# Gated cross-attention blocks with experts and a quantised feed-forward

A Trainium2 kernel in raw Bass, and a series of changes to it. Each change is traced through the code, then its result is given.

The kernel keeps 2048 tokens of width 256 in `m.x` and runs stages that normalise them, attend, pass them through eight experts and through a quantised feed-forward, all but the normalising ones adding a gated result back into `m.x`. In `stage_norm` vector computes statistics and normalised rows, scalar takes square roots, and the tensor engine transposes tiles into PSUM slots, from which scalar and vector make a high and a low half. In `stage_attention` the tensor engine projects and multiplies, scalar takes exponentials, vector finds maxima and reciprocals, gpsimd splits weights and adds sums, and sync moves operands; the head groups run in a loop whose last trip is peeled. Counting semaphores order the engines: a producer's instruction increments one and each consumer waits for a count, including waits by an engine on its own earlier instructions. Ring buffers and PSUM banks are reused after such a wait.

## The inputs

The reference program's inputs, by name, type and shape:

~~~text
x: float32 [1, 2048, 256]
ctx_1024: float32 [1, 1601, 256]
mask_BxS2_bk0: bool [1, 1601]
g_xattn: float32 [2]
g_ffn: float32 [2]
L0_xattn_g1: float32 [256]
L0_xattn_b1: float32 [256]
L0_xattn_g2: float32 [256]
L0_xattn_b2: float32 [256]
L0_xattn_Wq: float32 [256, 1024]
L0_xattn_Wkv: float32 [256, 2048]
L0_xattn_Wout: float32 [1024, 256]
L0_ffn_router_w: float32 [256, 8]
L0_ffn_router_b: float32 [8]
L0_ffn_W1: float32 [8, 256, 128]
L0_ffn_b1: float32 [8, 128]
L0_ffn_W2: float32 [8, 128, 256]
L0_ffn_b2: float32 [8, 256]
L1_xattn_Wq: float32 [256, 256]
L1_xattn_bq: float32 [256]
L1_xattn_Wk: float32 [256, 256]
L1_xattn_bk: float32 [256]
L1_xattn_Wv: float32 [256, 256]
L1_xattn_bv: float32 [256]
L1_xattn_Wo: float32 [256, 256]
L1_xattn_bo: float32 [256]
L1_ffn_w_gate: float32 [1024, 256]
L1_ffn_w_up: float32 [1024, 256]
L1_ffn_w_down: float32 [256, 1024]
~~~

## The kernel

This version passes the check below. Parts that the changes do not touch are left out, as marked.

~~~python
import concourse.bass as bass
from concourse import mybir
from contextlib import ExitStack
FP32 = mybir.dt.float32
FP16 = mybir.dt.float16
BF16 = mybir.dt.bfloat16
ALU = mybir.AluOpType
ACT = mybir.ActivationFunctionType
AX = mybir.AxisListType
P = 128
D = 256
DC = D // P
TOK = 2048
NX = TOK // P
CTX = 1601
NCT = -(-CTX // P)
CTXP = NCT * P
CTX_LAST = CTX - (NCT - 1) * P
QB = 512
NU = TOK // QB
HALF = P // 2
EPS = 1e-5
WSCALE = 16.0
MASKED = -1e30
RY = 3
AHEAD = 2
NEXT_AT = NU - AHEAD
LATE = 5
NE, EF = 8, 128
FF = 1024
ROUND = 1.5 * 2.0 ** 23
# ... lines 32 to 36 left out
class Semaphores:
    def __init__(self, nc, tag):
        self.nc, self.tag, self.all = nc, tag, []
    def __call__(self, name):
        self.all.append(self.nc.alloc_semaphore(f"{self.tag}_{name}"))
# ... lines 42 to 50 left out
def allocate(nc, ctx):
    m = Memory()
    def sb(name, shape, dt=FP32):
        return ctx.enter_context(nc.sbuf_tensor(name, shape, dt))
# ... lines 55 to 61 left out
    m.slot = [ctx.enter_context(nc.psum_tensor(f"slot{n}", [P, 1024], FP32)) for n in range(2)]
    m.bank = [ctx.enter_context(nc.psum_tensor(f"bank{n}", [P, 512], FP32)) for n in range(2)]
    m.wide = ctx.enter_context(nc.psum_tensor("wide", [P, 1024], FP32))
    return m
def stage_setup(nc, m, x_in, gates_in):
    with Semaphores(nc, "setup") as sem, ExitStack() as ctx:
        gates = ctx.enter_context(nc.sbuf_tensor("gates_raw", [P, 4], FP32))
# ... lines 69 to 73 left out
        def _(sp):
            sp.dma_start(gates[:, :], gates_in[0:1, :].broadcast_to([P, 4])).then_inc(gates_sem, 16)
            sp.dma_start(m.x[:, :, :], x_in.rearrange("(t p) d -> p t d", p=P)).then_inc(x_in_sem, 16)
            sp.wait_ge(x_in_sem, 16)
        @block.gpsimd
        def _(pool):
            nc.gpsimd.memset(m.ident[:, :], 0.0).then_inc(zeroed, 1)
            pool.wait_ge(zeroed, 1)
            nc.gpsimd.affine_select(out=m.ident[:, :], in_=m.ident[:, :], compare_op=ALU.not_equal, fill=1.0,
                                    base=0, pattern=[[-1, P]], channel_multiplier=1)
        @block.scalar
        def _(act):
            act.wait_ge(gates_sem, 16)
            nc.scalar.activation(m.tg[:, :], gates[:, :], ACT.Tanh)
def stage_norm(nc, m, tag, src, nt, hi=None, lo=None, norms=1, affine=None, load=None, rows=None):
    groups = [list(range(a, min(a + 4, nt))) for a in range(0, nt, 4)] if rows is None else []
    with Semaphores(nc, tag) as sem, ExitStack() as ctx:
        def sb(name, shape, dt=FP32):
            return ctx.enter_context(nc.sbuf_tensor(f"{tag}_{name}", shape, dt))
        stats = sb("stats", [P, nt, 6])
        mv = sb("mv", [P, nt, 2])
        std = sb("std", [P, nt])
        rstd = sb("rstd", [P, nt])
        var2 = sb("var2", [P, nt])
        eps = sb("eps", [P, 1])
        xn = sb("xn", [P, nt, D]) if rows is None else rows
        y = sb("y", [P, 2, 512])
        gb = sb("gb", [P, 2, DC])
        loaded, gb_loaded = sem("loaded"), sem("gb_loaded")
        padded, eps_set, stats_done = sem("padded"), sem("eps_set"), sem("stats_done")
        var2_done = sem("var2_done")
        aggregated, std_done, rstd_done, normed = sem("aggregated"), sem("std_done"), sem("rstd_done"), sem("normed")
        turned, y_ready, hi_done, lo_done = sem("turned"), sem("y_ready"), sem("hi_done"), sem("lo_done")
        block = ctx.enter_context(nc.Block())
# ... lines 108 to 111 left out
        def _(sp):
            if load is not None:
                full = (nt - 1) * P
                sp.dma_start(src[:, 0:nt - 1, :], load[0:full, :].rearrange("(t p) d -> p t d", p=P)).then_inc(loaded, 16)
                sp.wait_ge(padded, 1)
                sp.dma_start(src[0:CTX_LAST, nt - 1, :], load[full:full + CTX_LAST, :]).then_inc(loaded, 16)
            if affine is not None:
                sp.dma_start(gb[:, :, :], affine).then_inc(gb_loaded, 16)
        @block.vector
        def _(dve):
            nc.vector.memset(eps[:, :], EPS).then_inc(eps_set, 1)
            if load is not None:
                nc.vector.memset(src[:, nt - 1, :], 0.0).then_inc(padded, 1)
                dve.wait_ge(loaded, 16 * n_load)
            for t in range(nt):
                nc.vector.bn_stats(stats[:, t, :], src[:, t, :]).then_inc(stats_done, 1)
            for t in range(nt):
                dve.wait_ge(stats_done, t + 1)
                nc.vector.bn_aggr(mv[:, t, :], stats[:, t, :]).then_inc(aggregated, 1)
            dve.wait_ge(std_done, 1)
            nc.vector.reciprocal(rstd[:, :], std[:, :]).then_inc(rstd_done, 1)
            dve.wait_ge(rstd_done, 1)
            dve.wait_ge(aggregated, nt)
            if norms == 2:
                nc.vector.tensor_tensor(var2[:, :], mv[:, :, 1], rstd[:, :], ALU.mult).then_inc(rstd_done, 1)
                dve.wait_ge(rstd_done, 2)
                nc.vector.tensor_tensor(var2[:, :], var2[:, :], rstd[:, :], ALU.mult).then_inc(var2_done, 1)
                dve.wait_ge(std_done, 2)
                nc.vector.reciprocal(var2[:, :], std[:, :]).then_inc(rstd_done, 1)
                dve.wait_ge(rstd_done, 3)
                nc.vector.tensor_tensor(rstd[:, :], rstd[:, :], var2[:, :], ALU.mult).then_inc(rstd_done, 1)
                dve.wait_ge(rstd_done, 4)
            for t in range(nt):
                nc.vector.tensor_scalar(xn[:, t, :], src[:, t, :], mv[:, t, 0:1], rstd[:, t:t + 1],
                                        ALU.subtract, ALU.mult).then_inc(normed, 1)
            for g, tiles in enumerate(groups):
                w = len(tiles) * P
                for c in range(DC):
                    n = g * DC + c
                    dve.wait_ge(hi_done, n + 1)
                    nc.vector.tensor_tensor(lo[:, c, g * 512:g * 512 + w], y[:, n % 2, 0:w],
                                            hi[:, c, g * 512:g * 512 + w], ALU.subtract).then_inc(lo_done, 1)
        @block.scalar
        def _(act):
            act.wait_ge(eps_set, 1)
            act.wait_ge(aggregated, nt)
            nc.scalar.activation(std[:, :], mv[:, :, 1], ACT.Sqrt, bias=eps[:, 0:1]).then_inc(std_done, 1)
            if norms == 2:
                act.wait_ge(var2_done, 1)
                nc.scalar.activation(std[:, :], var2[:, :], ACT.Sqrt, bias=eps[:, 0:1]).then_inc(std_done, 1)
            if affine is not None:
                act.wait_ge(gb_loaded, 16)
            for g, tiles in enumerate(groups):
                w = len(tiles) * P
                for c in range(DC):
                    n = g * DC + c
                    act.wait_ge(turned, n + 1)
                    if n >= 2:
                        act.wait_ge(lo_done, n - 1)
                    if affine is None:
                        nc.scalar.activation(y[:, n % 2, 0:w], m.slot[n % 2][:, 0:w], ACT.Copy).then_inc(y_ready, 1)
                    else:
                        nc.scalar.activation(y[:, n % 2, 0:w], m.slot[n % 2][:, 0:w], ACT.Identity,
                                             bias=gb[:, 1, c:c + 1], scale=gb[:, 0, c:c + 1]).then_inc(y_ready, 1)
                    act.wait_ge(y_ready, n + 1)
                    nc.scalar.activation(hi[:, c, g * 512:g * 512 + w], y[:, n % 2, 0:w], ACT.Copy).then_inc(hi_done, 1)
        @block.tensor
        def _(pe):
            for g, tiles in enumerate(groups):
                pe.wait_ge(normed, tiles[-1] + 1)
                for c in range(DC):
                    n = g * DC + c
                    if n >= 2:
                        pe.wait_ge(y_ready, n - 1)
                    for j, t in enumerate(tiles):
                        last = nc.tensor.transpose(m.slot[n % 2][:, j * P:(j + 1) * P], xn[:, t, c * P:(c + 1) * P],
                                                   m.ident[:, :])
                    last.then_inc(turned, 1)
class Attention:
    def __init__(self, name, latents, head, heads, q_scale, biased, gate):
# ... lines 192 to 208 left out
        self.qblock = P // heads
        self.nblock = QB // self.qblock
        self.mchunks = [(a, 512, False) for a in range(0, self.nl * P, 512)]
        self.mchunks += [(a, CTXP // 4, True) for a in range(0, CTXP, CTXP // 4)]
        self.msteps = len(self.mchunks) * self.nblock
        n = 4 if latents else 2
        self.kparts = [(j * self.nt // n, (j + 1) * self.nt // n) for j in range(n)]
        self.pool_tiles = [t for t in range(self.nt) if t * 20 // 29 != (t + 1) * 20 // 29] if not self.stacked else []
        self.dve_tiles = [t for t in range(self.nt) if t not in self.pool_tiles] if not self.stacked else []
        if self.stacked:
            self.raw_at, self.den_after, self.att_at, self.out_after = 3, 4, 10, 14
        else:
            self.raw_at, self.den_after, self.att_at, self.out_after = 2, 4, 10, 13
        self.turn_after, self.res_at = 7, self.out_after + 2
def stage_attention(nc, m, a, w_in, wo_in, mask_in, bv_in=None, bo_in=None, ahead_of_use=()):
    NT, NL, KEYS = a.nt, a.nl, a.keys
    NK, NV = len(a.kchunks), len(a.vgroups)
    NKQ = NK + NU
    MS = a.msteps
    G, PITCH, QW, NB, RP = a.heads, a.pitch, a.qblock, a.nblock, a.ring
    PAIRS = G // 2
    NS = NT * PAIRS
    STEPS, TILES = NU * NS, NU * NT
    n_pass = 1 if a.stacked else 2
    with Semaphores(nc, a.name) as sem, ExitStack() as ctx:
        def sb(name, shape, dt=FP32):
            return ctx.enter_context(nc.sbuf_tensor(f"{a.name}_{name}", shape, dt))
# ... lines 236 to 292 left out
        block = ctx.enter_context(nc.Block())
        def summed(tiles, i, u, n):
            return (i * NU + u) * (len(tiles) - 1) + n + 1
        def place(i, u):
            return i * NU + u + 1
# ... lines 298 to 317 left out
        def ahead(i, u):
            return i * NU + u + AHEAD
        def groups_before(it):
            return it * NKQ + (it - 1) * NV if not isinstance(it, int) or it else 0
# ... lines 322 to 324 left out
        def _(sp):
# ... lines 326 to 368 left out
            def group(i, last=False):
                if not last:
                    sp.wait_ge(w_split, i + 2)
                    sp.wait_ge(zeros_set, 1)
                    sp.dma_start(w_st[:, :], w_in[i + 2, :, :]).then_inc(w_loaded, 16)
                lay_shift(i, 1)
                sp.wait_ge(out_ready, place(i, 0))
                sp.wait_ge(zeros_set, 1)
                sp.dma_start(wo[:, :], wo_in[i, :, :]).then_inc(wo_loaded, 16)
                lay_shift(i, 2)
                if last:
                    lay_shift(i, 3)
                    return
                sp.wait_ge(next_ready, i + 2)
                lay_q(0, i)
                lay_q(1, i)
                lay_shift(i, 3)
                lay_q(2, i)
                lay_k(0, i)
                lay_shift(i + 1, 0)
                for n in range(1, len(a.kparts)):
                    lay_k(n, i)
                lay_q(3, i)
            sp.wait_ge(w_split, 1)
            sp.dma_start(w_st[:, :], w_in[1, :, :]).then_inc(w_loaded, 16)
            sp.wait_ge(next_ready, 1)
# ... lines 395 to 404 left out
        def _(pool):
            def split(n):
                scale = wscale[:, 0:1].broadcast_to([P, 3 * DC * P])
                pool.wait_ge(w_loaded, n * 16 + 16)
                nc.gpsimd.tensor_tensor(w_hi[:, :], w_st[:, 0:3 * DC * P], scale, ALU.mult)
                if a.biased:
                    nc.gpsimd.tensor_tensor(qk_bias[:, :], w_st[:, 3 * DC * P:], bscale[:, :], ALU.mult)
                nc.gpsimd.tensor_tensor(w16[:, :], w_st[:, 0:3 * DC * P], scale, ALU.mult).then_inc(split16, 1)
                pool.wait_ge(split16, n + 1)
                nc.gpsimd.tensor_tensor(w_lo[:, :], w16[:, :], w_hi[:, :], ALU.subtract).then_inc(w_split, 1)
            def divide(i, u):
                pool.wait_ge(raw_ready, place(i, u))
                pool.wait_ge(inverted, place(i, u))
                nc.gpsimd.tensor_tensor(att[:, :], att[:, :], rden[:, :], ALU.mult).then_inc(att_ready, 1)
            def residual(i, u):
                pool.wait_ge(gated_ready, place(i, u))
                pool.wait_ge(res_added, place(i, u))
                o = (u - 1) % NU
                xs = m.x[:, 4 * o:4 * o + 4, :].rearrange("p t d -> p (t d)")
                nc.gpsimd.tensor_tensor(xs, gated[:, :], xs, ALU.add).then_inc(res_added, 1)
            def add(i, u, t):
                n, k = a.pool_tiles.index(t) - 1, u * NT + t
                if n < 0:
                    return
                if n == 0 and u:
                    pool.wait_ge(den_ready, place(i, u - 1))
                pool.wait_ge(probs_ready, i * STEPS + k + 1)
                if n == 0:
                    before = prob[:, (u * NT + a.pool_tiles[0]) % RP, :]
                else:
                    before = acc_p[:, u % 2, :]
                    pool.wait_ge(added_p, summed(a.pool_tiles, i, u, n))
                nc.gpsimd.tensor_tensor(acc_p[:, u % 2, :], before, prob[:, k % RP, :], ALU.add).then_inc(added_p, 1)
            def group(i, last=False):
                for u in range(NU):
                    for t in range(NS):
                        if u == NU - 1 and t == 0 and not last:
                            pool.wait_ge(proj_read, groups_before(i + 2))
                            split(i + 2)
                        if t == a.att_at:
                            divide(i, u)
                        if t == a.res_at:
                            residual(i, u)
                        if t in a.pool_tiles:
                            add(i, u, t)
            nc.gpsimd.memset(wscale[:, :], WSCALE)
            if a.biased:
                nc.gpsimd.memset(bscale[:, 1:2], 1.0)
                nc.gpsimd.memset(bscale[:, 0:1], a.q_scale)
            nc.gpsimd.memset(w16[:, 0:1], 0.0).then_inc(wscale_set, 1)
            pool.wait_ge(wscale_set, 1)
            split(0)
            nc.gpsimd.memset(qdiag[:, :, :, :], 0.0).then_inc(diag_zeroed, 1)
            pool.wait_ge(diag_zeroed, 1)
            for h in range(G):
                lo = 0 if a.stacked else HALF
                nc.gpsimd.memset(k_op[h][-1][lo:P, :], 1.0)
                ins = nc.gpsimd.memset(q_op[h][-1][lo:P, :], 0.0)
            ins.then_inc(zeros_set, 1)
            pool.wait_ge(zeros_set, 1)
            pool.wait_ge(proj_read, NKQ)
            split(1)
            pool.wait_ge(prep, 1)
            if a.biased:
                for t in range(NX):
                    nc.gpsimd.tensor_tensor(m.x[:, t, :], m.x[:, t, :], bos[:, :], ALU.add)
            nc.gpsimd.memset(gated[:, 0:1], 0.0).then_inc(res_added, 1)
            with pool.Fori(0, a.groups - 1) as i:
                group(i)
# ... lines 474 to 477 left out
        def _(act):
            def project_values(it):
                g0, y0 = groups_before(it), y_before(it)
                for n, tiles in enumerate(a.vgroups):
                    w = len(tiles) * P
                    act.wait_ge(proj_done, g0 + n + 1)
                    src = bank_of(n)[:, 0:w]
                    if a.biased:
                        act.wait_ge(y_used, y0 + n - RY + 1)
                        nc.scalar.activation(y[:, n % RY, 0:w], src, ACT.Copy, scale=1.0 / WSCALE).then_inc(proj_read, 1)
                    else:
                        dst = val[:, tiles[0]:tiles[-1] + 1, :].rearrange("p t c -> p (t c)")
                        nc.scalar.activation(dst, src, ACT.Copy, scale=1.0 / WSCALE).then_inc(proj_read, 1)
            def project_next(it, n0):
                g0, y0, yn = groups_before(it), y_before(it), n0 if a.biased else 0
                for j in range(NKQ):
                    n, b = n0 + j, (yn + j) % RY
                    w = a.kchunks[j][1] if j < NK else QB
                    act.wait_ge(proj_done, g0 + n + 1)
                    wait(act, y_used, y0 + yn + j - RY + 1)
                    src = bank_of(n)[:, 0:w]
                    scale = (1.0 if j < NK else a.q_scale) / WSCALE
                    if a.biased:
                        bias = qk_bias[:, 1:2] if j < NK else qk_bias[:, 0:1]
                        nc.scalar.activation(y[:, b, 0:w], src, ACT.Identity, bias=bias, scale=scale).then_inc(proj_read, 1)
                    else:
                        nc.scalar.activation(y[:, b, 0:w], src, ACT.Copy, scale=scale).then_inc(proj_read, 1)
            def take_raw(i, u):
                act.wait_ge(av_done, (i * NU + u) * NT + 1)
                nc.scalar.activation(att[:, :], m.bank[(u - 1) % 2][:, :], ACT.Copy).then_inc(raw_ready, 1)
            def gate_outputs(i, u, slot):
                act.wait_ge(out_ready, place(i, u))
                nc.scalar.activation(gated[:, :], m.slot[slot][:, :], ACT.Copy, scale=m.tg[:, a.gate:a.gate + 1]).then_inc(gated_ready, 1)
            def group(i, last=False):
                project_values(i + 1)
                if not a.stacked:
                    act.wait_ge(added_p, summed(a.pool_tiles, i, 0, 0))
                    act.wait_ge(added_v, summed(a.dve_tiles, i, 0, 0))
                for u in range(NU):
                    if u == NEXT_AT and not last:
                        project_next(i + 1, NV)
                    for t in range(NS):
                        k = u * NS + t
                        if t == a.raw_at:
                            take_raw(i, u)
                        if t == a.out_after + 1:
                            gate_outputs(i, u, slots.index(("out", u, 0)) % 2)
                        act.wait_ge(scores_ready, i * STEPS + k + 1)
                        if k >= RP:
                            o = (k - RP) // PAIRS
                            act.wait_ge(av_done, i * TILES + o + 2)
                            for tiles, added in ((a.pool_tiles, added_p), (a.dve_tiles, added_v)):
                                if o % NT in tiles:
                                    act.wait_ge(added, summed(tiles, i, o // NT, max(tiles.index(o % NT), 1)))
                        slot = slots.index(("scores", u, t))
                        nc.scalar.activation(prob[:, k % RP, :], m.slot[slot % 2][:, :], ACT.Exp,
                                             bias=mbias[:, t // PAIRS:t // PAIRS + 1]).then_inc(probs_ready, 1)
            act.wait_ge(w_split, 1)
            project_next(0, 0)
            act.wait_ge(prep, 1)
            with act.Fori(0, a.groups - 1) as i:
                group(i)
            group(a.groups - 1, last=True)
# ... lines 541 to 543 left out
        def _(dve):
            chain = [0]
            link_sem = sem("dve_chain")
            def link(ins):
                chain[0] += 1
                ins.then_inc(link_sem, 1)
                dve.wait_ge(link_sem, chain[0])
            link(nc.vector.memset(mbias[:, :], 0.0))
            nc.vector.memset(wo[:, :], 0.0)
            nc.vector.memset(m.bank[1][:, :], 1.0)
            if not a.stacked:
# ... lines 555 to 557 left out
            if a.stacked:
                row = m.ident[:, :].rearrange("p (g c) -> p g c", c=PITCH)[:, :, PITCH // 2:PITCH // 2 + 1]
                nc.vector.tensor_copy(spread[:, :].rearrange("p (g c) -> p g c", c=PITCH), row.broadcast_to([P, G, PITCH]))
            dve.wait_ge(mask_loaded, 32)
            nc.vector.tensor_copy(valid[:, :], valid_u8[:, :])
            link(nc.vector.tensor_scalar(mbias[:, NL:NT], mcol_u8[:, :], -1.0, -MASKED, ALU.add, ALU.mult))
            if a.biased:
                dve.wait_ge(bias_loaded, 32)
                ones_cols = bv[:, :, :].rearrange("p n (h c) -> p (n h) c", c=PITCH)[:, :, PITCH // 2:]
                link(nc.vector.memset(ones_cols, 1.0))
                link(nc.vector.tensor_scalar(bos[:, :], bo[:, :], m.tg[:, a.gate:a.gate + 1], None, ALU.mult))
            nc.vector.memset(rden[:, 0:1], 0.0).then_inc(prep, 1)
            nc.vector.memset(rden[:, 1:2], 0.0).then_inc(av_done, 1)
            nc.vector.memset(rden[:, 2:3], 0.0).then_inc(added_p, 1)
            nc.vector.memset(rden[:, 3:4], 0.0).then_inc(added_v, 1)
            def project_values(it, group):
                g0 = groups_before(it)
                for n, tiles in enumerate(a.vgroups if a.biased else []):
                    w = len(tiles)
                    dve.wait_ge(proj_read, g0 + n + 1)
                    row = bv[:, group:group + 1, :] if isinstance(group, int) else bv[:, bass.ds(group, 1), :]
                    nc.vector.tensor_tensor(val[:, tiles[0]:tiles[-1] + 1, :],
                                            y[:, n % RY, 0:w * P].rearrange("p (t c) -> p t c", c=P),
                                            row.broadcast_to([P, w, P]), ALU.add).then_inc(y_used, 1)
            def project_next(it, n0):
                g0, yn = groups_before(it), n0 if a.biased else 0
                for c in range(len(a.kparts)):
                    wait(dve, k_laid[c], it * 16 * 3 * G)
                for j in range(NKQ):
                    key = j < NK
                    if not key:
                        wait(dve, q_laid[j - NK], it * 16 * 3 * G)
                    c0, w = a.kchunks[j][:2] if key else ((j - NK) * QB, QB)
                    hi, lo = (kn_hi, kn_lo) if key else (qn_hi, qn_lo)
                    own = y[:, (yn + j) % RY, 0:w]
                    dve.wait_ge(proj_read, g0 + n0 + j + 1)
                    nc.vector.tensor_copy(hi[:, c0:c0 + w], own).then_inc(hi_ready, 1)
                    dve.wait_ge(hi_ready, it * NKQ + j + 1)
                    nc.vector.tensor_tensor(lo[:, c0:c0 + w], own, hi[:, c0:c0 + w], ALU.subtract).then_inc(y_used, 1)
                    if key and not a.kchunks[j][2]:
                        b0 = c0 - NL * P
                        km = kmask[:, b0:b0 + w]
                        nc.vector.scalar_tensor_tensor(km, hi[:, c0:c0 + w], k0[:, 0:1], valid[:, b0:b0 + w],
                                                       ALU.subtract, ALU.mult).then_inc(kmask_part, 1)
                        dve.wait_ge(kmask_part, it * (NK - NL // 4) + (j - NL // 4) + 1)
                        nc.vector.tensor_scalar(km, km, k0[:, 0:1], None, ALU.add)
                    if not key:
                        for h in range(G):
                            r = slice(h * PITCH, (h + 1) * PITCH)
                            b = c0 // QW
                            ins = nc.vector.tensor_copy(qdiag[r, b:b + NB, h, :],
                                                        hi[r, c0:c0 + w].rearrange("p (b q) -> p b q", q=QW))
                ins.then_inc(next_ready, 1)
# ... lines 611 to 617 left out
            def max_of_unit(unit):
                dve.wait_ge(max_used, unit * MS + MS)
                nc.vector.tensor_reduce(neg_max[:, :], part_max[:, :, :], AX.X, ALU.max, negate=True).then_inc(neg_ready, 1)
            def shift_of_unit(unit):
                dve.wait_ge(neg_turned, unit + 1)
                wait(dve, shift_laid, unit * 16 * G)
                nc.vector.tensor_copy(shift[:, :], wide[0][0:NB, 0:P]).then_inc(shift_ready, 1)
            def add(i, u, t):
                if t not in a.dve_tiles[1:]:
                    return
# ... lines 628 to 633 left out
                else:
                    before = acc_v[:, u % 2, :]
                    dve.wait_ge(added_v, summed(a.dve_tiles, i, u, n))
                nc.vector.tensor_tensor(acc_v[:, u % 2, :], before, prob[:, k % RP, :], ALU.add).then_inc(added_v, 1)
            def invert(i, u, piece):
                if piece == 0:
                    dve.wait_ge(den_ready, place(i, u))
                c = slice(piece * P, (piece + 1) * P)
                ins = nc.vector.reciprocal(rden[:, c], m.bank[(u - 1) % 2][:, c])
                if piece == QB // P - 1:
                    ins.then_inc(inverted, 1)
            def group(i, last=False):
                project_values(i + 1, i)
                for u in range(NU):
                    finding = not last or u < AHEAD
                    if u == NEXT_AT and not last:
                        project_next(i + 1, NV)
                    s = 0
                    for t in range(NS):
                        if 0 <= t - a.den_after - 1 < QB // P:
                            invert(i, u, t - a.den_after - 1)
                        if t == a.turn_after + 1 and (not last or u < AHEAD + 1):
                            shift_of_unit(ahead(i, u) - 1)
                        for _ in range(places[u][t] if finding else 0):
                            max_step(ahead(i, u), s)
                            s += 1
                        if not a.stacked:
                            if t:
                                add(i, u, t - 1)
                            elif u:
                                add(i, u - 1, NT - 1)
                    if finding:
                        max_of_unit(ahead(i, u))
                if not a.stacked:
                    add(i, NU - 1, NT - 1)
            k0 = kn_hi[:, NL * P:NL * P + 1]
            dve.wait_ge(diag_zeroed, 1)
            project_next(0, 0)
            for u in range(AHEAD):
                for s in range(MS):
# ... lines 674 to 677 left out
            with dve.Fori(0, a.groups - 1) as i:
                group(i)
            group(a.groups - 1, last=True)
            for piece in range(QB // P):
                invert(a.groups, 0, piece)
        @block.tensor
        def _(pe):
            def project_values(it):
                g0 = groups_before(it)
                pe.wait_ge(w_split, it + 1)
                for n, tiles in enumerate(a.vgroups):
                    wait(pe, proj_read, g0 + n - 3 if n >= 4 else 0)
# ... lines 690 to 697 left out
            def project_next(it, n0):
                g0 = groups_before(it)
                wait(pe, w_split, 1 if n0 == 0 else 0)
                for j in range(NKQ):
                    n, key = n0 + j, j < NK
                    c0, w, tokens = a.kchunks[j] if key else ((j - NK) * QB, QB, True)
                    src = (m.xh, m.xl) if tokens else (m.ch, m.cl)
                    c1 = c0 if tokens else c0 - NL * P
                    wait(pe, proj_read, g0 + n - 3 if n >= 4 else 0)
                    for q, (wt, half) in enumerate([(w_hi, 0), (w_hi, 1), (w_lo, 0)]):
                        for c in range(DC):
                            ins = nc.tensor.matmul(bank_of(n)[:, 0:w], weights(wt, 1 if key else 0, c), src[half][:, c, c1:c1 + w],
                                                   start=(q == 0 and c == 0), stop=(q == 2 and c == DC - 1))
                    ins.then_inc(proj_done, 1)
            max_before = [None, None]
            def max_step(unit, s, u):
# ... lines 714 to 717 left out
                nc.tensor.matmul(wide[s % 2][:, 0:w], qdiag[:, u * NB + j, :, :].rearrange("p h q -> p (h q)"), src,
                                 start=True, stop=True).then_inc(max_ready, 1)
                max_before[s % 2] = (max_used, s + 1)
            def wide_free(unit, bank):
                if max_before[bank] is None:
                    wait(pe, max_used, unit * MS)
                elif max_before[bank][0] is max_used:
                    pe.wait_ge(max_used, unit * MS + max_before[bank][1])
                else:
                    pe.wait_ge(shift_ready, unit)
            def turn(unit):
                pe.wait_ge(neg_ready, unit)
                wide_free(unit, 0)
                nc.tensor.transpose(wide[0][0:NB, 0:P], neg_max[:, :], m.ident[:, :]).then_inc(neg_turned, 1)
                max_before[0] = (shift_ready, None)
            def free_slot(i, k, groups):
# ... lines 734 to 834 left out
def stage_experts(nc, m, gate, rw_in, rb_in, w1_in, b1_in, w2_in, b2_in):
    NB = TOK // QB
    STEPS = NB * NE
    with Semaphores(nc, "moe") as sem, ExitStack() as ctx:
        def sb(name, shape, dt=FP32):
            return ctx.enter_context(nc.sbuf_tensor(f"moe_{name}", shape, dt))
# ... lines 841 to 871 left out
        def _(sp):
            sp.wait_ge(zeroed, 1)
            sp.dma_start(rw[:, :, :], rw_in.rearrange("(c p) e -> p c e", p=P)).then_inc(loaded, 16)
            sp.dma_start(b2[0:NE, :], b2_in).then_inc(loaded, 16)
            sp.dma_start(b1[:, :], b1_in).then_inc(loaded, 16)
            sp.dma_start(rb[:, :], rb_in[0:1, :].broadcast_to([P, NE])).then_inc(loaded, 16)
            for c in range(DC):
                sp.dma_start(w1[:, c, :, :], w1_in[:, c * P:(c + 1) * P, :].rearrange("e p f -> p e f")).then_inc(loaded, 16)
            sp.dma_start(w2[:, :, :], w2_in.rearrange("e f d -> f e d")).then_inc(loaded, 16)
        @block.gpsimd
        def _(pool):
            for n, (w, hi, lo, _) in enumerate(splits):
                pool.wait_ge(w_hi_done, 2 * n + 2)
                nc.gpsimd.tensor_tensor(flat(lo), flat(w), flat(hi), ALU.subtract).then_inc(w_ready, 1)
        @block.scalar
        def _(act):
            act.wait_ge(loaded, 16 * 7)
            for n, (w, hi, lo, s) in enumerate(splits):
                nc.scalar.activation(flat(w), flat(w), ACT.Copy, scale=s).then_inc(w_hi_done, 1)
                act.wait_ge(w_hi_done, 2 * n + 1)
                nc.scalar.activation(flat(hi), flat(w), ACT.Copy).then_inc(w_hi_done, 1)
            act.wait_ge(shifted, 1)
            nc.scalar.activation(flat(lg), flat(lg), ACT.Exp).then_inc(exp_done, 1)
            for g in range(NB):
                act.wait_ge(wt_turned, g + 1)
                nc.scalar.activation(wt_h[:, g * QB:(g + 1) * QB], sbank(g), ACT.Copy).then_inc(wt_read, 1)
            for n in range(STEPS):
                e = n % NE
                act.wait_ge(h_ready, n + 1)
                if n >= 2:
                    act.wait_ge(y_done, n - 1)
                nc.scalar.activation(h[:, n % 2, :], hbank(n), ACT.Gelu, bias=b1[:, e:e + 1], scale=1.0 / WSCALE).then_inc(h_done, 1)
                act.wait_ge(y_done, n + 1)
                if n >= 2:
                    act.wait_ge(step_used, n - 1)
                nc.scalar.activation(y_h[:, n % 2, :], y[:, n % 2, :], ACT.Copy).then_inc(yh_done, 1)
# ... lines 908 to 910 left out
            def link(ins):
                chain[0] += 1
                ins.then_inc(dvec, 1)
                dve.wait_ge(dvec, chain[0])
# ... lines 915 to 947 left out
            def residual(b):
                dve.wait_ge(step_used, (b + 1) * NE)
                for z in range(2):
                    xs = m.x[:, 4 * b + 2 * z:4 * b + 2 * z + 2, :].rearrange("p t d -> p (t d)")
                    ins = nc.vector.scalar_tensor_tensor(xs, obank(b, z), tgs[:, 0:1], xs, ALU.mult, ALU.add)
                ins.then_inc(out_used, 1)
# ... lines 954 to 1028 left out
def stage_quantised(nc, m, xn, gate, wf):
    KF = FF // P
    with Semaphores(nc, "ffn") as sem, ExitStack() as ctx:
        def sb(name, shape, dt=FP32):
            return ctx.enter_context(nc.sbuf_tensor(f"ffn_{name}", shape, dt))
# ... lines 1034 to 1053 left out
        def _(dve):
            chain = [0]
            def link(ins):
                chain[0] += 1
                ins.then_inc(dvec, 1)
                dve.wait_ge(dvec, chain[0])
# ... lines 1060 to 1074 left out
            nc.vector.tensor_scalar(gain[:, :], wmean[:, 2:3], m.tg[:, gate:gate + 1], None, ALU.mult)
            nc.vector.tensor_scalar(us[:, :], adq[:, :], wmean[:, 1:2], None, ALU.mult).then_inc(scales_ready, 1)
            for n in range(3):
                link(nc.vector.tensor_scalar(wf[n][:, :], wf[n][:, :], wscale[:, n:n + 1], ROUND, ALU.mult, ALU.add))
                link(nc.vector.tensor_scalar(wf[n][:, :], wf[n][:, :], ROUND, 1.0, ALU.subtract, ALU.min))
                nc.vector.tensor_scalar(wq[n][:, :], wf[n][:, :], -1.0, None, ALU.max).then_inc(wq_done, 1)
            def take_x(t):
                dve.wait_ge(xt_turned, t + 1)
                nc.vector.tensor_scalar(xt[:, t % 3, :, :].rearrange("p c q -> p (c q)"), m.bank[0][:, 0:D], -128.0, None, ALU.max).then_inc(xt_ready, 1)
            def residual(t):
                dve.wait_ge(down_ready, t + 1)
                nc.vector.scalar_tensor_tensor(m.x[:, t, :], m.bank[1][:, 0:D], hdq[:, t % 2:t % 2 + 1], m.x[:, t, :], ALU.mult, ALU.add).then_inc(x_done, 1)
            take_x(0)
            take_x(1)
            for t in range(NX):
                dve.wait_ge(up_ready, t + 1)
                dve.wait_ge(silu_done, t + 1)
                nc.vector.scalar_tensor_tensor(hh[:, t % 2, :], m.slot[1][:, :], us[:, t:t + 1], sg[:, t % 2, :],
                                               ALU.mult, ALU.mult).then_inc(h_done, 1)
                dve.wait_ge(h_done, t + 1)
                mx = hmax[:, t % 2:t % 2 + 1]
                link(nc.vector.tensor_reduce(mx, hh[:, t % 2, :], AX.X, ALU.max, apply_absolute_value=True))
                if t:
                    residual(t - 1)
                link(nc.vector.tensor_scalar(mx, mx, 1e-5, 1.0 / 127.0, ALU.max, ALU.mult))
                link(nc.vector.reciprocal(hscale[:, t % 2:t % 2 + 1], mx))
                link(nc.vector.tensor_scalar(hh[:, t % 2, :], hh[:, t % 2, :], hscale[:, t % 2:t % 2 + 1], ROUND, ALU.mult, ALU.add))
                nc.vector.tensor_scalar(hh[:, t % 2, :], hh[:, t % 2, :], ROUND, 127.0, ALU.subtract, ALU.min).then_inc(hi_ready, 1)
                link(nc.vector.tensor_scalar(hdq[:, t % 2:t % 2 + 1], mx, gain[:, :], None, ALU.mult))
                if t + 2 < NX:
                    take_x(t + 2)
            residual(NX - 1)
        @block.gpsimd
        def _(pool):
            pool.wait_ge(scales_ready, 1)
            for t in range(NX):
                if t >= 2:
                    pool.wait_ge(xt_turned, t - 1)
                nc.gpsimd.tensor_scalar(xi[:, t % 2, :], xn[:, t, :], ascale[:, t:t + 1], ROUND, ALU.mult, ALU.add).then_inc(xi_part, 1)
                pool.wait_ge(xi_part, t + 1)
                nc.gpsimd.tensor_scalar(xi[:, t % 2, :], xi[:, t % 2, :], ROUND, 127.0, ALU.subtract, ALU.min).then_inc(xi_ready, 1)
        def take_h(t, act):
            act.wait_ge(h_turned, t + 1)
            if t >= 2:
# ... lines 1119 to 1121 left out
        def _(act):
            act.wait_ge(scales_ready, 1)
            for t in range(NX):
                act.wait_ge(gate_ready, t + 1)
                if t >= 2:
                    act.wait_ge(h_done, t - 1)
                nc.scalar.activation(sg[:, t % 2, :], m.slot[0][:, :], ACT.Silu, scale=gs[:, t:t + 1]).then_inc(silu_done, 1)
                if t:
                    take_h(t - 1, act)
            take_h(NX - 1, act)
        @block.tensor
        def _(pe):
            pe.wait_ge(wsum_done, 1)
            nc.tensor.matmul(m.bank[0][:, 0:3], ones[:, :], wsum[:, :], start=True, stop=True).then_inc(wmean_done, 1)
            def turn_x(t):
                pe.wait_ge(xi_ready, t + 1)
                pe.wait_ge(scales_ready, 1) if t == 0 else pe.wait_ge(xt_ready, t)
                for c in range(DC):
                    ins = nc.tensor.transpose(m.bank[0][:, c * P:(c + 1) * P], xi[:, t % 2, c * P:(c + 1) * P], m.ident[:, :])
                ins.then_inc(xt_turned, 1)
            def gate_up(t):
                pe.wait_ge(xt_ready, t + 1)
                for n, (slot, used, ready) in enumerate(((m.slot[0], silu_done, gate_ready), (m.slot[1], h_done, up_ready))):
                    if t == 0:
                        pe.wait_ge(wq_done, n + 1)
                    else:
                        pe.wait_ge(used, t)
                    for z in range(2):
                        for c in range(DC):
                            ins = nc.tensor.matmul(slot[:, z * 512:(z + 1) * 512], xt[:, t % 3, c, :],
                                                   wq[n][:, c * FF + z * 512:c * FF + (z + 1) * 512], start=(c == 0), stop=(c == DC - 1))
                    ins.then_inc(ready, 1)
            def turn_h(t):
# ... lines 1155 to 1179 left out
def stage_context(nc, m, ctxt_in):
    with Semaphores(nc, "context") as sem, ExitStack() as ctx:
        c32 = ctx.enter_context(nc.sbuf_tensor("ctx_t", [P, DC, CTXP], FP32))
# ... lines 1183 to 1187 left out
        def _(sp):
            sp.dma_start(c32[:, :, 0:CTX], ctxt_in.rearrange("(c p) t -> p c t", p=P)).then_inc(loaded, 16)
        @block.gpsimd
        def _(pool):
            nc.gpsimd.memset(c32[:, :, CTX:CTXP], 0.0).then_inc(padded, 1)
        @block.vector
        def _(dve):
            dve.wait_ge(loaded, 16)
            dve.wait_ge(padded, 1)
            for c in range(DC):
                nc.vector.tensor_copy(m.ch[:, c, :], c32[:, c, :]).then_inc(hi_done, 1)
            for c in range(DC):
                dve.wait_ge(hi_done, c + 1)
                nc.vector.tensor_tensor(m.cl[:, c, :], c32[:, c, :], m.ch[:, c, :], ALU.subtract)
# ... lines 1202 to 1206 left out
        def _(sp):
            sp.dma_start(out.rearrange("(t p) d -> p t d", p=P), m.x[:, :, :]).then_inc(stored, 16)
            sp.wait_ge(stored, 16)
def flamingo_kernel(nc, t, out, stages=4):
    with ExitStack() as ctx:
        m = allocate(nc, ctx)
        stage_setup(nc, m, t["x"], t["gates"])
        if stages >= 1:
            with nc.sbuf_tensor("ctx_rows", [P, NCT, D], FP32) as rows:
# ... lines 1216 to 1221 left out
        if stages >= 3:
            stage_norm(nc, m, "nx2", m.x, NX, m.xh, m.xl)
            stage_context(nc, m, t["ctxt"])
            wf = [ctx.enter_context(nc.sbuf_tensor(f"ffn_w{n}", [P, FF * DC], FP32)) for n in range(3)]
# ... lines 1226 to 1230 left out
        if stages >= 4:
            with nc.sbuf_tensor("xn_rows", [P, NX, D], FP32) as rows:
# ... lines 1233 to 1282 left out
def kernel(**inputs):
# ... lines 1284 to 1288 left out
    t = {k[3:]: nc.dram_tensor(k, v.shape, mybir.dt.from_np(v.dtype), kind="ExternalInput").ap() for k, v in arrays.items()}
    out = nc.dram_tensor("out_x", (TOK, D), FP32, kind="ExternalOutput").ap()
# ... lines 1291 to 1294 left out
~~~

## The check

Each version is built for the chip and then run in the instruction-level simulator with its race detector on. The run must end, and the outputs must be finite and agree with the reference within bounds. A version can fail by a data race (a PSUM bank conflict among them), a semaphore race, a deadlock, NaN or inf, wrong values, a read of memory that it has not written, or a refusal by the build. The simulator fills memory that was never written with NaN and refuses most reads of bytes that still belong to an earlier tile.

## Change 1, to the kernel above

~~~diff
--- before.py
+++ after.py
@@ -532,9 +532,8 @@
                         slot = slots.index(("scores", u, t))
                         nc.scalar.activation(prob[:, k % RP, :], m.slot[slot % 2][:, :], ACT.Exp,
                                              bias=mbias[:, t // PAIRS:t // PAIRS + 1]).then_inc(probs_ready, 1)
-            act.wait_ge(w_split, 1)
+            act.wait_ge(prep, 1)
             project_next(0, 0)
-            act.wait_ge(prep, 1)
             with act.Fori(0, a.groups - 1) as i:
                 group(i)
             group(a.groups - 1, last=True)
@@ -548,7 +547,8 @@
                 chain[0] += 1
                 ins.then_inc(link_sem, 1)
                 dve.wait_ge(link_sem, chain[0])
-            link(nc.vector.memset(mbias[:, :], 0.0))
+            nc.vector.memset(mbias[:, :], 0.0)
+            nc.vector.memset(qdiag[:, :, :, :], 0.0)
             nc.vector.memset(wo[:, :], 0.0)
             nc.vector.memset(m.bank[1][:, :], 1.0)
             if not a.stacked:
@@ -558,6 +558,13 @@
             if a.stacked:
                 row = m.ident[:, :].rearrange("p (g c) -> p g c", c=PITCH)[:, :, PITCH // 2:PITCH // 2 + 1]
                 nc.vector.tensor_copy(spread[:, :].rearrange("p (g c) -> p g c", c=PITCH), row.broadcast_to([P, G, PITCH]))
+            for h in range(G):
+                for op, v in ((k_op, 1.0), (q_op, 0.0)):
+                    t = op[h][-1]
+                    lo = 0 if a.stacked else HALF
+                    link(nc.vector.memset(t[lo:P, :], 0.0))
+                    link(nc.vector.memset(t[HALF:HALF + 1, :], v))
+            nc.vector.memset(rden[:, :], 0.0).then_inc(zeros_set, 1)
             dve.wait_ge(mask_loaded, 32)
             nc.vector.tensor_copy(valid[:, :], valid_u8[:, :])
             link(nc.vector.tensor_scalar(mbias[:, NL:NT], mcol_u8[:, :], -1.0, -MASKED, ALU.add, ALU.mult))
@@ -566,10 +573,14 @@
                 ones_cols = bv[:, :, :].rearrange("p n (h c) -> p (n h) c", c=PITCH)[:, :, PITCH // 2:]
                 link(nc.vector.memset(ones_cols, 1.0))
                 link(nc.vector.tensor_scalar(bos[:, :], bo[:, :], m.tg[:, a.gate:a.gate + 1], None, ALU.mult))
+                for t in range(NX):
+                    ins = nc.vector.tensor_tensor(m.x[:, t, :], m.x[:, t, :], bos[:, :], ALU.add)
+                link(ins)
             nc.vector.memset(rden[:, 0:1], 0.0).then_inc(prep, 1)
             nc.vector.memset(rden[:, 1:2], 0.0).then_inc(av_done, 1)
             nc.vector.memset(rden[:, 2:3], 0.0).then_inc(added_p, 1)
             nc.vector.memset(rden[:, 3:4], 0.0).then_inc(added_v, 1)
+            nc.vector.memset(rden[:, 4:5], 0.0).then_inc(res_added, 1)
             def project_values(it, group):
                 g0 = groups_before(it)
                 for n, tiles in enumerate(a.vgroups if a.biased else []):
@@ -667,7 +678,6 @@
                 if not a.stacked:
                     add(i, NU - 1, NT - 1)
             k0 = kn_hi[:, NL * P:NL * P + 1]
-            dve.wait_ge(diag_zeroed, 1)
             project_next(0, 0)
             for u in range(AHEAD):
                 for s in range(MS):
~~~

The change adds memsets of qdiag, k_op and q_op, the bos addition and a res_added increment to vector, drops vector's diag_zeroed wait, and makes scalar wait on prep before project_next. Two things are to be checked: whether all gpsimd and vector writes to qdiag, k_op and q_op are mutually ordered, and whether m.x receives bos exactly once, with res_added counting as its waiters expect.

Vector now runs `nc.vector.memset(qdiag[:, :, :, :], 0.0)` as its second setup instruction, with no wait before it. gpsimd keeps its own `nc.gpsimd.memset(qdiag[:, :, :, :], 0.0)`. Ahead of that it waits on `wscale_set`, and inside `split(0)` on `w_loaded` and `split16`: its own increments and a DMA's. `pool.wait_ge(prep, 1)` comes only after `split(1)`. Two engines thus write all of `qdiag` with no semaphore between them. With `dve.wait_ge(diag_zeroed, 1)` dropped, no printed wait holds vector's later `tensor_copy` into `qdiag` behind gpsimd's zeros either. The `k_op` and `q_op` rows have two unordered writers as well.

For `m.x`, a biased stage adds `bos` in vector's new loop before `prep`, and gpsimd's loop after `prep` adds it again. `res_added` likewise reaches 2 before the first `residual`, where `place(0, 0)` asks for 1.

Those faults lie behind gpsimd's wait on `prep`. The `qdiag` memset comes directly after `split(0)`, so the unordered double write of `qdiag` is met first.

Verdict: it fails with a data race.

Result: the version failed with a data race.

~~~text
RaceCondition: Single-core race (core 0)
WRITE(a0_q_diag) without proper synchronization with prior op WRITE(a0_q_diag) which is DVE instruction #114, but this WRITE is only synchronized with DVE instructions through #112.
Prior Instruction I-3197 : DVE Memset out=[dt.uint32@a0_q_diag_set:[[2048, 128], [1, 2048]]] mode=Const constant=0 
Current Instruction I-711 :  PL Memset out=[dt.float16@a0_q_diag_set:[[4096, 128], [1, 4096]]] mode=Const constant=0  update:S[a0_diag_zeroed]++1
~~~

## Change 2, to the kernel above

This one passes the check and is taken as given; a later change starts from it.

~~~diff
--- before.py
+++ after.py
@@ -461,7 +461,6 @@
                 nc.gpsimd.memset(k_op[h][-1][lo:P, :], 1.0)
                 ins = nc.gpsimd.memset(q_op[h][-1][lo:P, :], 0.0)
             ins.then_inc(zeros_set, 1)
-            pool.wait_ge(zeros_set, 1)
             pool.wait_ge(proj_read, NKQ)
             split(1)
             pool.wait_ge(prep, 1)
~~~

## Change 3, to the kernel above

~~~diff
--- before.py
+++ after.py
@@ -94,14 +94,12 @@
         mv = sb("mv", [P, nt, 2])
         std = sb("std", [P, nt])
         rstd = sb("rstd", [P, nt])
-        var2 = sb("var2", [P, nt])
         eps = sb("eps", [P, 1])
         xn = sb("xn", [P, nt, D]) if rows is None else rows
         y = sb("y", [P, 2, 512])
         gb = sb("gb", [P, 2, DC])
         loaded, gb_loaded = sem("loaded"), sem("gb_loaded")
         padded, eps_set, stats_done = sem("padded"), sem("eps_set"), sem("stats_done")
-        var2_done = sem("var2_done")
         aggregated, std_done, rstd_done, normed = sem("aggregated"), sem("std_done"), sem("rstd_done"), sem("normed")
         turned, y_ready, hi_done, lo_done = sem("turned"), sem("y_ready"), sem("hi_done"), sem("lo_done")
         block = ctx.enter_context(nc.Block())
@@ -123,27 +121,22 @@
             if load is not None:
                 nc.vector.memset(src[:, nt - 1, :], 0.0).then_inc(padded, 1)
                 dve.wait_ge(loaded, 16 * n_load)
-            for t in range(nt):
-                nc.vector.bn_stats(stats[:, t, :], src[:, t, :]).then_inc(stats_done, 1)
-            for t in range(nt):
-                dve.wait_ge(stats_done, t + 1)
-                nc.vector.bn_aggr(mv[:, t, :], stats[:, t, :]).then_inc(aggregated, 1)
-            dve.wait_ge(std_done, 1)
-            nc.vector.reciprocal(rstd[:, :], std[:, :]).then_inc(rstd_done, 1)
-            dve.wait_ge(rstd_done, 1)
-            dve.wait_ge(aggregated, nt)
-            if norms == 2:
-                nc.vector.tensor_tensor(var2[:, :], mv[:, :, 1], rstd[:, :], ALU.mult).then_inc(rstd_done, 1)
-                dve.wait_ge(rstd_done, 2)
-                nc.vector.tensor_tensor(var2[:, :], var2[:, :], rstd[:, :], ALU.mult).then_inc(var2_done, 1)
-                dve.wait_ge(std_done, 2)
-                nc.vector.reciprocal(var2[:, :], std[:, :]).then_inc(rstd_done, 1)
-                dve.wait_ge(rstd_done, 3)
-                nc.vector.tensor_tensor(rstd[:, :], rstd[:, :], var2[:, :], ALU.mult).then_inc(rstd_done, 1)
-                dve.wait_ge(rstd_done, 4)
-            for t in range(nt):
-                nc.vector.tensor_scalar(xn[:, t, :], src[:, t, :], mv[:, t, 0:1], rstd[:, t:t + 1],
-                                        ALU.subtract, ALU.mult).then_inc(normed, 1)
+            for r in range(norms):
+                a = src if r == 0 else xn
+                if r:
+                    dve.wait_ge(normed, nt * r)
+                for t in range(nt):
+                    nc.vector.bn_stats(stats[:, t, :], a[:, t, :]).then_inc(stats_done, 1)
+                for t in range(nt):
+                    dve.wait_ge(stats_done, r * nt + t + 1)
+                    nc.vector.bn_aggr(mv[:, t, :], stats[:, t, :]).then_inc(aggregated, 1)
+                dve.wait_ge(std_done, r + 1)
+                nc.vector.reciprocal(rstd[:, :], std[:, :]).then_inc(rstd_done, 1)
+                dve.wait_ge(rstd_done, r + 1)
+                dve.wait_ge(aggregated, (r + 1) * nt)
+                for t in range(nt):
+                    nc.vector.tensor_scalar(xn[:, t, :], a[:, t, :], mv[:, t, 0:1], rstd[:, t:t + 1],
+                                            ALU.subtract, ALU.mult).then_inc(normed, 1)
             for g, tiles in enumerate(groups):
                 w = len(tiles) * P
                 for c in range(DC):
@@ -154,11 +147,9 @@
         @block.scalar
         def _(act):
             act.wait_ge(eps_set, 1)
-            act.wait_ge(aggregated, nt)
-            nc.scalar.activation(std[:, :], mv[:, :, 1], ACT.Sqrt, bias=eps[:, 0:1]).then_inc(std_done, 1)
-            if norms == 2:
-                act.wait_ge(var2_done, 1)
-                nc.scalar.activation(std[:, :], var2[:, :], ACT.Sqrt, bias=eps[:, 0:1]).then_inc(std_done, 1)
+            for r in range(norms):
+                act.wait_ge(aggregated, (r + 1) * nt)
+                nc.scalar.activation(std[:, :], mv[:, :, 1], ACT.Sqrt, bias=eps[:, 0:1]).then_inc(std_done, 1)
             if affine is not None:
                 act.wait_ge(gb_loaded, 16)
             for g, tiles in enumerate(groups):
@@ -209,16 +200,17 @@
         self.qblock = P // heads
         self.nblock = QB // self.qblock
         self.mchunks = [(a, 512, False) for a in range(0, self.nl * P, 512)]
-        self.mchunks += [(a, CTXP // 4, True) for a in range(0, CTXP, CTXP // 4)]
+        w = -(-CTX // 8) * 2
+        self.mchunks += [(a, w, True) for a in range(0, CTX, w)]
         self.msteps = len(self.mchunks) * self.nblock
         n = 4 if latents else 2
         self.kparts = [(j * self.nt // n, (j + 1) * self.nt // n) for j in range(n)]
         self.pool_tiles = [t for t in range(self.nt) if t * 20 // 29 != (t + 1) * 20 // 29] if not self.stacked else []
         self.dve_tiles = [t for t in range(self.nt) if t not in self.pool_tiles] if not self.stacked else []
         if self.stacked:
-            self.raw_at, self.den_after, self.att_at, self.out_after = 3, 4, 10, 14
+            self.raw_at, self.den_after, self.pieces, self.att_at, self.out_after = 3, 4, 8, 14, 17
         else:
-            self.raw_at, self.den_after, self.att_at, self.out_after = 2, 4, 10, 13
+            self.raw_at, self.den_after, self.pieces, self.att_at, self.out_after = 2, 4, 4, 10, 13
         self.turn_after, self.res_at = 7, self.out_after + 2
 def stage_attention(nc, m, a, w_in, wo_in, mask_in, bv_in=None, bo_in=None, ahead_of_use=()):
     NT, NL, KEYS = a.nt, a.nl, a.keys
@@ -638,9 +630,9 @@
             def invert(i, u, piece):
                 if piece == 0:
                     dve.wait_ge(den_ready, place(i, u))
-                c = slice(piece * P, (piece + 1) * P)
+                c = slice(piece * QB // a.pieces, (piece + 1) * QB // a.pieces)
                 ins = nc.vector.reciprocal(rden[:, c], m.bank[(u - 1) % 2][:, c])
-                if piece == QB // P - 1:
+                if piece == a.pieces - 1:
                     ins.then_inc(inverted, 1)
             def group(i, last=False):
                 project_values(i + 1, i)
@@ -650,7 +642,7 @@
                         project_next(i + 1, NV)
                     s = 0
                     for t in range(NS):
-                        if 0 <= t - a.den_after - 1 < QB // P:
+                        if 0 <= t - a.den_after - 1 < a.pieces:
                             invert(i, u, t - a.den_after - 1)
                         if t == a.turn_after + 1 and (not last or u < AHEAD + 1):
                             shift_of_unit(ahead(i, u) - 1)
@@ -678,7 +670,7 @@
             with dve.Fori(0, a.groups - 1) as i:
                 group(i)
             group(a.groups - 1, last=True)
-            for piece in range(QB // P):
+            for piece in range(a.pieces):
                 invert(a.groups, 0, piece)
         @block.tensor
         def _(pe):
~~~

The change makes stage_norm run a full normalisation pass per norm, narrows the context mchunks, and splits invert into a.pieces with later att_at and out_after when stacked. Two things are to be checked: whether the tensor engine's normed wait admits transposes of xn only after the last pass, and whether all invert pieces finish before divide reads rden and before their m.bank is rewritten.

Each pass issues `nt` `tensor_scalar` instructions on `xn`, each with `.then_inc(normed, 1)`. For `m.x`, `nt` = `NX` = 16, so with `norms` = 2 the count is 16 after the first pass and 32 after the second. The tensor engine's line is untouched: `pe.wait_ge(normed, tiles[-1] + 1)`, that is 4, 8, 12 and 16 for its four groups. All four thresholds are reached inside the first pass, so transposes can read `xn` after one normalisation.

The second pass writes the same `xn[:, t, :]`. Before it, vector waits on `normed`, `stats_done`, `std_done`, `rstd_done` and `aggregated`, which vector and scalar raise; none is raised by the tensor engine. The transpose that reads a tile and the `tensor_scalar` that overwrites it are therefore unordered, and a transpose that wins the race carries once-normalised rows.

In `invert` the increment of `inverted` rides piece `a.pieces - 1`, the last on vector's strict FIFO queue, and `divide` waits for it. That part does not rescue `xn`, which is rewritten while the tensor engine may still be reading it.

Verdict: it fails with a data race.

Result: the version failed with a data race.

~~~text
RaceCondition: Single-core race (core 0)
WRITE(nx0_xn) without proper synchronization with prior op READ(nx0_xn) which is PE instruction #27, but this WRITE is only synchronized with PE instructions through #26.
Prior Instruction I-496 :  PE Matmult wait:S[nx0_normed]>=4 out=[dt.float32@slot0_set:[[1024, 128], [1, 128]]] in=[dt.float32@ident_set:[[128, 128], [1, 128]], dt.float32@nx0_xn_set:[[4096, 128], [1, 128]]] start_tensor_calc=True stop_tensor_calc=True is_transpose=True tile_size=(128, 128) tile_position=(0, 0) 
[cut]
~~~

## Change 4, on top of change 2

~~~diff
--- before.py
+++ after.py
@@ -547,7 +547,7 @@
                 chain[0] += 1
                 ins.then_inc(link_sem, 1)
                 dve.wait_ge(link_sem, chain[0])
-            link(nc.vector.memset(mbias[:, :], 0.0))
+            nc.vector.memset(mbias[:, :], 0.0)
             nc.vector.memset(wo[:, :], 0.0)
             nc.vector.memset(m.bank[1][:, :], 1.0)
             if not a.stacked:
~~~

The change issues vector's first memset of mbias without link, so vector no longer waits for it before going on. Two things are to be checked: whether that memset is ordered before the later tensor_scalar that writes mbias[:, NL:NT], and whether scalar's Exp reads of mbias are ordered behind the memset through prep.

`nc.vector.memset(mbias[:, :], 0.0)` writes every column of `mbias`, and now carries no increment. Later vector issues `link(nc.vector.tensor_scalar(mbias[:, NL:NT], ...))`, which writes some of those columns again. The printed wait between them is `dve.wait_ge(mask_loaded, 32)`, which counts DMA completions. `link` waits after the instruction it wraps, so the link on this `tensor_scalar` orders what follows it and not its own write. Two writes of `mbias[:, NL:NT]` thus stand on one engine with no printed semaphore wait that covers the first.

Scalar's `Exp` reads lie behind `act.wait_ge(prep, 1)`. That increment rides `nc.vector.memset(rden[:, 0:1], 0.0)`, issued after the link's wait on the `tensor_scalar`, so the reads come after both writes in vector's FIFO queue.

The Trainium skill's page VectorE: DVE Perf Modes reports that one intervening vector instruction removes the stale reads it measured, and several stand here; the rule broken is the race detector's. It takes no order from issue between two vector instructions, so the second write of `mbias` is unsynchronised with the first.

Verdict: it fails with a data race.

Result: the version failed with a data race.

~~~text
RaceCondition: Single-core race (core 0)
WRITE(a0_mask_bias) without proper synchronization with prior op WRITE(a0_mask_bias) which is DVE instruction #113, but this WRITE is only synchronized with DVE instructions through #112.
Prior Instruction I-3196 : DVE Memset out=[dt.float32@a0_mask_bias_set:[[29, 128], [1, 29]]] mode=Const constant=0 
Current Instruction I-3204 : DVE TensorScalarPtr out=[dt.float32@a0_mask_bias_set+16:[[29, 128], [1, 13]]] in=[dt.uint8@a0_mcol_u8_set:[[13, 128], [1, 13]], -1, 1000000000000000000000000000000] op0=AluOpType.add reverse0=False op1=AluOpType.mult reverse1=False apply_transpose=False is_tensor_scalar_addr=False is_scalar_tensor_tensor=False is_tensor_tensor_scan=False negate_second_output=False  update:S[a0_dve_chain]++1
Prior Instruction Traceback:
  File
~~~

## Change 5, to the kernel above

~~~diff
--- before.py
+++ after.py
@@ -94,14 +94,12 @@
         mv = sb("mv", [P, nt, 2])
         std = sb("std", [P, nt])
         rstd = sb("rstd", [P, nt])
-        var2 = sb("var2", [P, nt])
         eps = sb("eps", [P, 1])
         xn = sb("xn", [P, nt, D]) if rows is None else rows
         y = sb("y", [P, 2, 512])
         gb = sb("gb", [P, 2, DC])
         loaded, gb_loaded = sem("loaded"), sem("gb_loaded")
         padded, eps_set, stats_done = sem("padded"), sem("eps_set"), sem("stats_done")
-        var2_done = sem("var2_done")
         aggregated, std_done, rstd_done, normed = sem("aggregated"), sem("std_done"), sem("rstd_done"), sem("normed")
         turned, y_ready, hi_done, lo_done = sem("turned"), sem("y_ready"), sem("hi_done"), sem("lo_done")
         block = ctx.enter_context(nc.Block())
@@ -123,27 +121,22 @@
             if load is not None:
                 nc.vector.memset(src[:, nt - 1, :], 0.0).then_inc(padded, 1)
                 dve.wait_ge(loaded, 16 * n_load)
-            for t in range(nt):
-                nc.vector.bn_stats(stats[:, t, :], src[:, t, :]).then_inc(stats_done, 1)
-            for t in range(nt):
-                dve.wait_ge(stats_done, t + 1)
-                nc.vector.bn_aggr(mv[:, t, :], stats[:, t, :]).then_inc(aggregated, 1)
-            dve.wait_ge(std_done, 1)
-            nc.vector.reciprocal(rstd[:, :], std[:, :]).then_inc(rstd_done, 1)
-            dve.wait_ge(rstd_done, 1)
-            dve.wait_ge(aggregated, nt)
-            if norms == 2:
-                nc.vector.tensor_tensor(var2[:, :], mv[:, :, 1], rstd[:, :], ALU.mult).then_inc(rstd_done, 1)
-                dve.wait_ge(rstd_done, 2)
-                nc.vector.tensor_tensor(var2[:, :], var2[:, :], rstd[:, :], ALU.mult).then_inc(var2_done, 1)
-                dve.wait_ge(std_done, 2)
-                nc.vector.reciprocal(var2[:, :], std[:, :]).then_inc(rstd_done, 1)
-                dve.wait_ge(rstd_done, 3)
-                nc.vector.tensor_tensor(rstd[:, :], rstd[:, :], var2[:, :], ALU.mult).then_inc(rstd_done, 1)
-                dve.wait_ge(rstd_done, 4)
-            for t in range(nt):
-                nc.vector.tensor_scalar(xn[:, t, :], src[:, t, :], mv[:, t, 0:1], rstd[:, t:t + 1],
-                                        ALU.subtract, ALU.mult).then_inc(normed, 1)
+            for r in range(norms):
+                a = src if r == 0 else xn
+                if r:
+                    dve.wait_ge(normed, nt * r)
+                for t in range(nt):
+                    nc.vector.bn_stats(stats[:, t, :], a[:, t, :]).then_inc(stats_done, 1)
+                for t in range(nt):
+                    dve.wait_ge(stats_done, r * nt + t + 1)
+                    nc.vector.bn_aggr(mv[:, t, :], stats[:, t, :]).then_inc(aggregated, 1)
+                dve.wait_ge(std_done, r + 1)
+                nc.vector.reciprocal(rstd[:, :], std[:, :]).then_inc(rstd_done, 1)
+                dve.wait_ge(rstd_done, r + 1)
+                dve.wait_ge(aggregated, (r + 1) * nt)
+                for t in range(nt):
+                    nc.vector.tensor_scalar(xn[:, t, :], a[:, t, :], mv[:, t, 0:1], rstd[:, t:t + 1],
+                                            ALU.subtract, ALU.mult).then_inc(normed, 1)
             for g, tiles in enumerate(groups):
                 w = len(tiles) * P
                 for c in range(DC):
@@ -154,11 +147,9 @@
         @block.scalar
         def _(act):
             act.wait_ge(eps_set, 1)
-            act.wait_ge(aggregated, nt)
-            nc.scalar.activation(std[:, :], mv[:, :, 1], ACT.Sqrt, bias=eps[:, 0:1]).then_inc(std_done, 1)
-            if norms == 2:
-                act.wait_ge(var2_done, 1)
-                nc.scalar.activation(std[:, :], var2[:, :], ACT.Sqrt, bias=eps[:, 0:1]).then_inc(std_done, 1)
+            for r in range(norms):
+                act.wait_ge(aggregated, (r + 1) * nt)
+                nc.scalar.activation(std[:, :], mv[:, :, 1], ACT.Sqrt, bias=eps[:, 0:1]).then_inc(std_done, 1)
             if affine is not None:
                 act.wait_ge(gb_loaded, 16)
             for g, tiles in enumerate(groups):
@@ -178,7 +169,7 @@
         @block.tensor
         def _(pe):
             for g, tiles in enumerate(groups):
-                pe.wait_ge(normed, tiles[-1] + 1)
+                pe.wait_ge(normed, (norms - 1) * nt + tiles[-1] + 1)
                 for c in range(DC):
                     n = g * DC + c
                     if n >= 2:
~~~

The change replaces the var2 computation in stage_norm with a full normalisation pass per norm, the second in place on xn, and raises the tensor engine's normed threshold to match. Two things are to be checked: whether stats, mv, std and rstd are each rewritten only after the previous pass has read them, and whether the new normed threshold admits transposes only of final xn tiles.

Take `norms` = 2 and `nt` = 16. Before pass 1 vector waits `normed` ≥ 16, so every pass 0 `tensor_scalar` has finished reading `mv` and `rstd` and writing `xn`. `stats` was last read by `bn_aggr`, covered by `dve.wait_ge(aggregated, (r + 1) * nt)` in pass 0. `mv` was also read by scalar's `Sqrt`, covered by `dve.wait_ge(std_done, r + 1)`. Scalar rewrites `std` only at `aggregated` ≥ 32; those increments come from `bn_aggr` instructions issued after vector waited `rstd_done` ≥ 1, so the reciprocal has read the old `std`. `rstd` is rewritten behind `normed` ≥ 16. Each buffer's readers precede its second writer.

Pass 1 normalises `xn` in place, tile onto itself, after `stats_done` ≥ 32 has covered its `bn_stats` reads. The tensor engine now waits for 16 + 4, 16 + 8, 16 + 12 and 16 + 16. Vector issues the increments in tile order on a strict FIFO queue, so 20 means tiles 0 to 3 of pass 1, and 32 equals the total available. With `norms` = 1 the added term is zero and the threshold is `tiles[-1] + 1`.

Verdict: it passes the check.

Result: the version passed the check.
